# A change to a kernel

A Trainium2 kernel in raw Bass. Each change is traced through the code before it is run; then its result is given, and at the end why.

## The inputs

From the reference program:

~~~python
kernel_name = 'mk_decoder_preln_d4_seqx_r8_a0a6e4'
~~~

The reference program's inputs, by name, type and shape:

~~~text
x: float32 [16, 128, 128]
ctx_1024: float32 [16, 128, 128]
fside_SxS2_0: float32 [128, 128]
L0_attn_W_attn: float32 [128, 384]
L0_attn_W_proj: float32 [128, 128]
L0_xattn_ifgate_w: float32 [16, 384]
L0_xattn_ifgate_b: float32 [16]
L0_xattn_outnorm_w: float32 [128]
L0_ffn_w_gate: float32 [128, 8]
L0_ffn_w_noise: float32 [128, 8]
L0_ffn_Wd: float32 [8, 128, 64]
L0_ffn_bd: float32 [8, 64]
L0_ffn_Wu: float32 [8, 64, 128]
L0_ffn_bu: float32 [8, 128]
L1_attn_rotation_params: float32 [16, 8]
L1_attn_entangle_params: float32 [16, 8]
L1_xattn_ln_g: float32 [128]
L1_xattn_ln_b: float32 [128]
L1_xattn_cln_g: float32 [128]
L1_xattn_cln_b: float32 [128]
L1_xattn_Wq: float32 [128, 1024]
L1_xattn_Wkv: float32 [128, 128]
L1_xattn_Wo: float32 [1024, 128]
L1_xattn_Wff1: float32 [128, 1024]
L1_xattn_Wff2: float32 [512, 128]
L1_ffn_W1: float32 [512, 128]
L1_ffn_b1: float32 [512]
L1_ffn_W2: float32 [128, 512]
L1_ffn_b2: float32 [128]
L1_ffn_scale: float32 []
L2_attn_W_in: float32 [128, 512]
L2_attn_conv_w: float32 [256, 1, 4]
L2_attn_conv_b: float32 [256]
L2_attn_W_x: float32 [256, 96]
L2_attn_W_dt: float32 [64, 256]
L2_attn_b_dt: float32 [256]
L2_attn_A_log: float32 [256, 16]
L2_attn_D_param: float32 [256]
L2_attn_W_out: float32 [256, 128]
L2_xattn_W_q: float32 [128, 1024]
L2_xattn_W_k: float32 [128, 1024]
L2_xattn_W_v: float32 [128, 1024]
L2_xattn_W_out: float32 [1024, 128]
L2_xattn_b_out: float32 [128]
L2_ffn_w_gate: float32 [352, 128]
L2_ffn_w_up: float32 [352, 128]
L2_ffn_w_down: float32 [128, 352]
L3_attn_Wq: float32 [128, 512]
L3_attn_bq: float32 [512]
L3_attn_Wk: float32 [128, 512]
L3_attn_bk: float32 [512]
L3_attn_Wv: float32 [128, 512]
L3_attn_bv: float32 [512]
L3_attn_Wo: float32 [512, 128]
L3_attn_bo: float32 [128]
L3_attn_alpha: float32 [8, 64]
L3_attn_aug_param: float32 [1, 8, 64]
L3_attn_ln_scale: float32 [128]
L3_attn_ln_bias: float32 [128]
L3_xattn_w: float32 [1, 1, 128]
L3_xattn_u: float32 [1, 1, 128]
L3_ffn_gate_w: float32 [14, 128]
L3_ffn_w1: float32 [14, 128, 256]
L3_ffn_b1: float32 [14, 256]
L3_ffn_w2: float32 [14, 256, 128]
L3_ffn_b2: float32 [14, 128]
~~~

## The kernel

This version passes the check below. Parts that the changes do not touch are left out, as marked.

~~~python
from contextlib import ExitStack
import numpy as np
import concourse.bass as bass
from concourse import mybir
from concourse.alu_op_type import AluOpType as ALU
F32 = mybir.dt.float32
BF16 = mybir.dt.bfloat16
U32 = mybir.dt.uint32
I32 = mybir.dt.int32
ACT = mybir.ActivationFunctionType
AX = mybir.AxisListType
P = 128
NB = 16
D = 128
QUAD = 4
NQ = NB // QUAD
TOK = NB * P
QT = QUAD * P
# ... lines 19 to 50 left out
    _, lo, hi = spans(group)[0][name]
# ... lines 52 to 69 left out
class Scope:
    def __init__(self, nc, G, tag):
        self.nc, self.G, self.tag, self.stack, self.sems = nc, G, tag, ExitStack(), []
# ... lines 73 to 78 left out
    def sb(self, name, shape, dt=F32):
        return self.stack.enter_context(self.nc.sbuf_tensor(f"{self.tag}_{name}", shape, dt))
    def sem(self, name):
        handle = self.nc.alloc_semaphore(f"{self.tag}_{name}")
        self.sems.append(handle)
        return handle
# ... lines 85 to 95 left out
    def __init__(self, eng, sem, base=0):
        self.eng, self.sem, self.base, self.n = eng, sem, base, 0
# ... lines 98 to 119 left out
        link = Link(dve, own, (HALF + 6) * half)
# ... lines 121 to 143 left out
        link = Link(pool, own_pool, 5 * half)
# ... lines 145 to 151 left out
def variances(nc, dve, own, done, G, bs, eps, twice, link=None):
    st, both, apart, spread = (G.st[:, bs], *(G.spread[:, n, bs] for n in range(3)))
    link = link or Link(dve, own)
# ... lines 155 to 169 left out
    link = Link(pool, own)
# ... lines 171 to 176 left out
def normal(ops, G, b):
    return ops.tensor_scalar(G.xn[:, b, :], G.x[:, b, :], G.mean[:, b:b + 1], G.rs[:, b:b + 1], ALU.subtract, ALU.mult)
def keep_clock(nc, G, bank, n):
    for _ in range(n):
        nc.tensor.matmul(G.ps[:, bank, :], G.ident_bf[:], G.mask_kq_bf[:].unsqueeze(1).broadcast_to([P, 4, P]), start=True, stop=True)
class Ahead:
    def __init__(self, nc, G, s, first=NB - QUAD, twice=False, eps=1e-5):
        self.nc, self.G, self.first, self.twice, self.eps = nc, G, first, twice, eps
# ... lines 185 to 187 left out
        G.begun = self
# ... lines 189 to 212 left out
        self.nc, self.G, self.first, self.applied, self.twice, self.eps = nc, G, begun.first, begun.applied, begun.twice, begun.eps
# ... lines 214 to 236 left out
    def __init__(self, nc, G, s, weights, banks, gT=None, bT=None):
        self.nc, self.G, self.weights, self.banks, self.gT, self.bT = nc, G, weights, banks, gT, bT
        self.spent, G.spent = G.spent, []
        for handle in G.cleared:
            nc.release_semaphore(handle)
        G.cleared = []
        begun, G.begun = G.begun, None
# ... lines 244 to 251 left out
        nc, G = self.nc, self.G
# ... lines 253 to 259 left out
        nc, G = self.nc, self.G
# ... lines 261 to 268 left out
def layernorm(nc, G, tag, weights, src=None, outT=None, eps=1e-5, gT=None, bT=None, also=None, also_act=None,
              also_pool=None, also_pe=None, fetch=None, more=(), twice=False):
# ... lines 271 to 273 left out
        src, begun, G.begun = (lambda b: G.x[:, b, :]), G.begun, None
    first, G.started = not G.started, True
    spent, G.spent = G.spent, []
    for handle in G.cleared:
        nc.release_semaphore(handle)
    G.cleared = []
# ... lines 280 to 365 left out
def wide_attention(nc, G, cfg, gT=None, bT=None):
# ... lines 367 to 372 left out
    with Scope(nc, G, cfg.tag) as s:
# ... lines 374 to 406 left out
        for D in range(STEPS + 3):
            order += [("out", finished(D))] if finished(D) is not None else []
            order += due(D, 0) + due(D, 1)
        place = {entry: m for m, entry in enumerate(order)}
        made = {entry: n + 1 for n, entry in enumerate(e for e in order if e[0] != "out")}
        per = {kind: sum(name[0] == kind or name == "kv" and kind in "kv" for name in names) for kind in "qkv"}
        rank = {name: sum(other[0] == name[0] for other in names[:names.index(name)]) for name in names}
# ... lines 414 to 547 left out
        def _(act):
# ... lines 549 to 553 left out
            def exponentials(D, n):
                act.wait_ge(maxed, 2 * D + n + 1)
                after(act, turned, 2 * (D - 2) + n + 1)
                after(act, inverted, 2 * (D - 2) + n + 1)
                for g in range(HALF):
                    values = (biased[:, D % 2, n, :] if cfg.bias else S_of(D, n))[:, g * P:(g + 1) * P]
                    ins = nc.scalar.activation(probs[:, D % 2, n, g, :], values, ACT.Exp, bias=neg_max[:, D % 2, n, g:g + 1],
                                               accum_out=row_sum[:, D % 2, n, g:g + 1])
                ins.then_inc(exped, 1)
# ... lines 563 to 679 left out
def narrow_attention(nc, G, tag, w=None, q_scale=None, prepare=None):
# ... lines 681 to 688 left out
    first, G.started = not G.started, True
# ... lines 690 to 980 left out
        self.nc, self.G, self.w = nc, G, G.w["l3_rwkv"]
# ... lines 982 to 996 left out
        nc, G = self.nc, self.G
# ... lines 998 to 1003 left out
        quad = slice(t // 4 * QUAD, (t // 4 + 1) * QUAD)
# ... lines 1005 to 1013 left out
        link = Link(pool, self.zeroed)
# ... lines 1015 to 1020 left out
        nc, G = self.nc, self.G
# ... lines 1022 to 1065 left out
        quad = slice(q * QUAD, (q + 1) * QUAD)
# ... lines 1067 to 1069 left out
        quad = slice(q * QUAD, (q + 1) * QUAD)
# ... lines 1071 to 1091 left out
    LAST = NQ - 1
# ... lines 1093 to 1171 left out
        self.nc, self.G, self.w = nc, G, G.w["l2_mamba"]
# ... lines 1173 to 1184 left out
        nc, G = self.nc, self.G
# ... lines 1186 to 1188 left out
        nc, G, TAPS = self.nc, self.G, self.TAPS
# ... lines 1190 to 1195 left out
        nc, G = self.nc, self.G
# ... lines 1197 to 1200 left out
        nc, G, w, NS = self.nc, self.G, self.w, self.NS
# ... lines 1202 to 1210 left out
        link = Link(dve, self.own)
# ... lines 1212 to 1217 left out
        nc, G = self.nc, self.G
# ... lines 1219 to 1230 left out
def l1_ffn(nc, G, kept):
# ... lines 1232 to 1234 left out
    with Scope(nc, G, "l1_ffn") as s:
# ... lines 1236 to 1242 left out
        placed, biased, prepared, near_set, even_set, rows_made, rows_set, h_made, gelued, z_made, z_set, out_made, added = (
            s.sem(n) for n in ("placed", "biased", "prepared", "near_set", "even_set", "rows_made", "rows_set", "h_made", "gelued",
                               "z_made", "z_set", "out_made", "added"))
# ... lines 1246 to 1423 left out
def l2_xattn(nc, G):
    w = G.w["l2_xattn"]
    with Scope(nc, G, "l2_xattn_in") as s:
        bias = s.sb("bias", [P, 16, P])
        own = s.sem("own")
# ... lines 1429 to 1438 left out
def top_two(nc, dve, own, G, logits, top8, work, gates, n, nb=NB, link=None):
    link = link or Link(dve, own)
# ... lines 1441 to 1444 left out
    same, rank, more, keep = (work[:, j, :, :] for j in range(4))
# ... lines 1446 to 1460 left out
def l0_mlstm_and_moe(nc, G):
# ... lines 1462 to 1467 left out
    PAIRS = NB // 2
    with Scope(nc, G, "l0_mlstm") as s:
# ... lines 1470 to 1491 left out
        (prepared, gates_made, gates_set, logs_set, own, own_pool, rows_set, floor_set, cols_turned,
         cols_set, spread, high_set, high_taken, split_set, q_ready, e_made, s_made, exped, multiplied, summed, o_copied,
         o_turned, o_read, squared, ms_set, rrms_set, evened, added, half_set) = (s.sem(n) for n in (
# ... lines 1495 to 1512 left out
        (n_ready, n_scaled, n_normed, n_turned, n_stored, rated, less_set, less_exped, picked_set, gates_turned, gates_stored,
         m_blank, split3, made, relued, m_multiplied, out_made, m_added, c_normed, c_turned, c_stored) = (s.sem(n) for n in (
# ... lines 1515 to 1547 left out
        quad = lambda q: slice(q * QUAD, (q + 1) * QUAD)
        block = s.block()
        @block.tensor
        def _(pe):
# ... lines 1552 to 1582 left out
            for n, row in enumerate((a_row, neg_m)):
                for q in range(NQ):
                    picked = thrice[:, q, :, :].rearrange("p n k -> p (n k)")
# ... lines 1586 to 1633 left out
            def turn_tokens(q):
                pe.wait_ge(n_normed, QUAD * (q + 1))
                pe.wait_ge(gates_stored, q)
                for j in range(QUAD):
                    mm = nc.tensor.transpose(G.ps[:, N_BANK, j * P:(j + 1) * P], G.xn[:, q * QUAD + j, :], G.c["ident"])
                mm.then_inc(n_turned, 1)
            def rate(q):
                pe.wait_ge(n_stored, q + 1)
                pe.wait_ge(less_set, q)
                for j in range(QUAD):
                    mm = nc.tensor.matmul(l_at(q)[:, j * E:(j + 1) * E], G.xnT[:, q * QUAD + j, :], wm["wg"], start=True, stop=True)
                mm.then_inc(rated, 1)
            def turn_gates(q):
                pe.wait_ge(picked_set, q + 1)
                if q == 0:
                    pe.wait_ge(multiplied, NB)
                for j in range(QUAD):
                    mm = nc.tensor.matmul(G.ps[0:3 * E, N_BANK, j * P:(j + 1) * P], gates3[:, j, :, :].rearrange("p n e -> p (n e)"),
                                          G.ident_bf[:], start=True, stop=True)
                mm.then_inc(gates_turned, 1)
# ... lines 1654 to 1708 left out
        def _(act):
# ... lines 1710 to 1737 left out
            def take_tokens(q):
                act.wait_ge(n_turned, q)
                nc.scalar.copy(G.xnT[:, quad(q), :], heads4(G.ps[:, N_BANK, :])).then_inc(n_stored, 1)
# ... lines 1741 to 1749 left out
            def exponentials(q):
                act.wait_ge(less_set, q + 1)
                nc.scalar.activation(weight[:], less[:], ACT.Exp).then_inc(less_exped, 1)
            def take_gates(q):
                act.wait_ge(gates_turned, q + 1)
                act.wait_ge(m_blank, 1)
                after(act, out_made, q - 1)
                nc.scalar.copy(gatesT3[0:3 * E, q % 2, :], G.ps[0:3 * E, N_BANK, :]).then_inc(gates_stored, 1)
# ... lines 1758 to 1785 left out
        def _(dve):
# ... lines 1787 to 1829 left out
            def normals(q):
                dve.wait_ge(n_scaled, q + 1)
                for b in range(NB)[quad(q)]:
                    normal(nc.vector, G, b).then_inc(n_normed, 1)
# ... lines 1834 to 1941 left out
        def _(pool):
# ... lines 1943 to 1958 left out
            for pair in range(PAIRS):
# ... lines 1960 to 1968 left out
                nc.gpsimd.tensor_tensor(flat, flat, gain[:].unsqueeze(1).broadcast_to([P, 2, D]), ALU.mult).then_inc(evened, 1)
# ... lines 1970 to 1974 left out
def l2_mamba(nc, G, kept):
# ... lines 1976 to 1980 left out
    LAST = NQ * NS - 1
# ... lines 1982 to 1987 left out
    with Scope(nc, G, "l2_mamba") as s:
# ... lines 1989 to 2001 left out
        (zeroed, conv_made, xt_set, xc_set, z_made, zt_set, z_set,
         bc_raw, xd_made, xd_copied, high_set, high_taken, bc_set, dt_made, tanh_set, own, dtx0_set, dtx1_set,
         b_made, b_copied, c_made, c_copied, dA0_set, dA1_set, dBx0_set, dBx1_dve, dBx1_pool, h0_set, h1_set, hc0_set, hc1_set,
         sum0, sum1, skipped, y_set, out_made, added) = (s.sem(n) for n in (
# ... lines 2006 to 2385 left out
    link(v.tensor_reduce(scale, src, AX.X, ALU.max, apply_absolute_value=True))
# ... lines 2387 to 2394 left out
def l2_ffn_and_l3(nc, G):
    wf, w, we = G.w["l2_ffn"], G.w["l3_attn"], G.w["l3_moe"]
    I, IC = 352, [(0, 128), (128, 128), (256, 96)]
    H, DH, CH = 8, 64, 4
    E, EC = 14, 2
    LAST = NQ - 1
    with Scope(nc, G, "l23") as s:
# ... lines 2402 to 2417 left out
        large = s.sb("large", [P, 3 * CH * QT])
        q_sb, qk = (large[:, n * CH * QT:(n + 1) * CH * QT].rearrange("p (c t) -> p c t", c=CH) for n in range(2))
        keep = large[:, 2 * CH * QT:3 * CH * QT].rearrange("p (c b t) -> p c b t", c=CH, b=QUAD)
# ... lines 2421 to 2444 left out
        FIXED, MORE, X = 14, 7, EC * P + EC * D + EC
        TILES, GROUPS, PAIRS = FIXED + MORE, 6, 11
        rows = large[:, 0:2 * TILES * D].rearrange("p (n t d) -> p n t d", n=2, d=D)
        rowsT = s.sb("rowsT", [P, 2, QT])
# ... lines 2449 to 2454 stand in the diff
        place_of, past = s.sb("place_of", [P, QUAD, E]), s.sb("past", [P, QUAD, E])
# ... lines 2456 to 2458 left out
        weight = s.sb("weight", [P, NQ, 2, QUAD])
# ... lines 2460 to 2470 stand in the diff
             "h_turned", "h_copied", "f_made", "f_added", "rows_turned", "w_turned",
             "w_copied"))
        (t_ready, t_scaled, t_normed0, t_normed1, t_turned, t_copied) = (
            s.sem(n) for n in ("t_ready", "t_scaled", "t_normed0", "t_normed1", "t_turned", "t_copied"))
        (own, blank, dec_set, q_made, q_set, qk_set, s_made, s_copied, s_turned, shifted, exped, p_set, p_turned, p_copied,
         v_made, p_made, v_set, fed_set, aug_set, prod_set, o_set, out_made, out_copied, keep_set, var_ready, rstd, applied, added) = (s.sem(n) for n in (
             "own", "blank", "dec_set", "q_made", "q_set", "qk_set", "s_made", "s_copied", "s_turned", "shifted", "exped", "p_set",
             "p_turned", "p_copied", "v_made", "p_made", "v_set", "fed_set", "aug_set", "prod_set", "o_set", "out_made",
             "out_copied", "keep_set", "var_ready", "rstd", "applied", "added"))
        (pool_own, r_ready, r_scaled, shift_set, r_set, r_added, m_ready, m_scaled, m_normed) = (
            s.sem(n) for n in ("pool_own", "r_ready", "r_scaled", "shift_set", "r_set", "r_added",
                               "m_ready", "m_scaled", "m_normed"))
        (m_turned, m_copied, rated, less_max, e_exped, gates_set, gates_turned, gates_copied, h1_made, gelued, y_made, summed,
         bias_made, biased, finished, stored) = (s.sem(n) for n in (
             "m_turned", "m_copied", "rated", "less_max", "e_exped", "gates_set", "gates_turned", "gates_copied", "h1_made",
             "gelued", "y_made", "summed", "bias_made", "biased", "finished", "stored"))
        G.stored = True
# ... lines 2488 to 2490 left out
        LOADS, STORES = ((0, 4), (4, 12), (12, TILES)), ((0, 8), (8, 16), (16, TILES))
        tiles_in = lambda g: range(QUAD * g, min(QUAD * (g + 1), TILES))
        tiles_of_pair = lambda p: range(2 * p, min(2 * p + 2, TILES))
# ... lines 2494 to 2502 left out
        by_tiles = lambda a: a.rearrange("(t p) d -> p t d", p=P)
        block = s.block()
        quad = lambda q: slice(q * QUAD, (q + 1) * QUAD)
# ... lines 2506 to 2509 left out
        def _(sp):
            every = G.aps["l3_moe"][:, E:E + E * X]
            def load_rows(q):
                sp.wait_ge(scattered, 16 * 2 * QUAD * (q + 1))
                after(sp, rows_up, GROUPS * (q - 1))
# ... lines 2515 to 2517 left out
                for lo, hi in LOADS:
                    sp.dma_start(rows[:, q % 2, lo:hi, :], by_tiles(sorted_in[q])[:, lo:hi, :]).then_inc(rows_loaded[lo > 0], 16)
            def load_chosen(q):
                sp.wait_ge(owners_set, q + 1)
# ... lines 2522 to 2524 left out
                for m in range(MORE):
                    e = sp.snap(numbers[m], min_val=0, max_val=E - 1)
                    sp.dma_start(chosen[:, m, :], every[:, bass.ds(e * X, X)]).then_inc(chosen_loaded, 16)
            def store_results(q, part):
                lo, hi = STORES[part]
                sp.wait_ge(y_copied, GROUPS * q + (hi + QUAD - 1) // QUAD)
                sp.dma_start(by_tiles(sorted_out[q])[:, lo:hi, :], results[:, lo:hi, :]).then_inc(results_stored, 16)
            def store(q):
                sp.wait_ge(finished, q + 1)
                sp.dma_start(G.out[:, quad(q), :], G.x[:, quad(q), :]).then_inc(stored, 16)
# ... lines 2535 to 2541 stand in the diff
                store_results(q, 0)
# ... lines 2543 to 2553 left out
        def _(pe):
# ... lines 2555 to 2600 left out
            def project(q, j):
                pe.wait_ge(o_set, CH * (q + 1))
                if j == 0:
# ... lines 2604 to 2607 left out
                    nc.tensor.matmul(G.ps[:, O_BANK[q], :], G.c["ones_row"], w["bo"].unsqueeze(1).broadcast_to([1, QUAD, D]), start=True,
# ... lines 2609 to 2633 left out
            def attend(q):
# ... lines 2635 to 2642 left out
                for c in range(CH):
                    pe.wait_ge(qk_set, CH * q + c + 1)
                    mm = nc.tensor.matmul(G.ps[0:H, S_BANK, :], w["heads"][:, c * H:(c + 1) * H], qk[:, c, :], start=c == 0,
# ... lines 2646 to 2651 stand in the diff
                                          G.c["ident"][0:H, 0:H], start=True, stop=True)
                mm.then_inc(s_turned, 1)
# ... lines 2654 to 2662 stand in the diff
                                          G.ident_bf[:], start=True, stop=True)
                mm.then_inc(p_turned, 1)
                pe.wait_ge(p_copied, q + 1)
                for c in range(CH):
# ... lines 2667 to 2670 left out
                        v(c)
# ... lines 2672 to 2678 stand in the diff
                    gate_up(q + 2, 3)
            def turn_tokens(q):
                pe.wait_ge(m_normed, QUAD * (q + 1))
                after(pe, gates_copied, q)
                for j in range(QUAD):
                    mm = nc.tensor.transpose(G.ps[:, M_BANK, j * P:(j + 1) * P], G.xn[:, q * QUAD + j, :], G.c["ident"])
                mm.then_inc(m_turned, 1)
            def rate(q):
                pe.wait_ge(m_copied, q + 1)
                after(pe, less_max, q)
                after(pe, biased, q // 2 * 2)
                if q == 0:
                    pe.wait_ge(G.loaded["l3_moe"], 16)
                for j in range(QUAD):
                    mm = nc.tensor.matmul(G.ps[:, B_BANK, j * E:(j + 1) * E], G.xnT[:, q * QUAD + j, :], we["gate"], start=True, stop=True)
                mm.then_inc(rated, 1)
            def turn_gates(q):
                pe.wait_ge(gates_set, q + 1)
                pe.wait_ge(placed, q + 1)
                for j in range(QUAD):
                    mm = nc.tensor.transpose(G.ps[0:E, M_BANK, j * P:(j + 1) * P], gates[:, j, :], G.c["ident"])
                mm.then_inc(gates_turned, 1)
            def add_biases(q):
                pe.wait_ge(gates_copied, q + 1)
                pe.wait_ge(less_max, q // 2 * 2 + 2)
                after(pe, biased, q)
                for j in range(QUAD):
                    mm = nc.tensor.matmul(G.ps[:, B_BANK, j * P:(j + 1) * P], gates_one[:, j, :], we["b2"], start=True, stop=True)
                mm.then_inc(bias_made, 1)
            def rank(q):
                pe.wait_ge(picked, q + 1)
                pe.wait_ge(m_copied, q + 1)
                if q == 0:
                    pe.wait_ge(blank, 6)
                flat = picks[:].rearrange("p b e -> p (b e)")
                nc.tensor.matmul(G.ps[:, M_BANK, 0:QUAD * E], upto[:], flat, start=True, stop=False, skip_group_check=True)
                for j in range(QUAD - 1):
                    later = QUAD - 1 - j
                    nc.tensor.matmul(G.ps[:, M_BANK, (j + 1) * E:QUAD * E].rearrange("p (b e) -> p b e", e=E), all_ones[:],
                                     picks[:, j, :].unsqueeze(1).broadcast_to([P, later, E]),
                                     start=False, stop=j == QUAD - 2, skip_group_check=True)
                for j in range(QUAD):
                    mm = nc.tensor.matmul(G.ps[:, M_BANK, QUAD * E:QUAD * E + E], all_ones[:], picks[:, j, :], start=j == 0,
                                          stop=j == QUAD - 1, skip_group_check=True)
                mm.then_inc(ranked, 1)
            def turn_rows(gg):
                q, g = gg // GROUPS, gg % GROUPS
                pe.wait_ge(rows_loaded[g > 0], 16 * (1 if g == 0 else 2) * (q + 1))
# ... lines 2727 to 2731 left out
                mm.then_inc(rows_up, 1)
            def first(n):
                gg, p = group_of(n), n % PAIRS
                pe.wait_ge(rows_copied, gg + 1)
# ... lines 2736 to 2738 left out
                for j, t in enumerate(tiles_of_pair(p)):
                    if t >= FIXED:
                        pe.wait_ge(chosen_loaded, 16 * MORE * (n // PAIRS + 1))
# ... lines 2742 to 2745 left out
            def second(n):
                gg, p = group_of(n), n % PAIRS
                pe.wait_ge(gelued, n + 1)
                if first_pair(gg) == n:
                    after(pe, y_copied, gg - 1)
# ... lines 2751 to 2770 left out
            for q in range(NQ):
# ... lines 2772 to 2778 stand in the diff
            add_biases(0)
# ... lines 2780 to 2785 left out
            rank(1)
            turn_gates(1)
            for n in range(PAIRS * NQ):
                second(n)
                if n + 3 in begun_at:
# ... lines 2791 to 2806 stand in the diff
                act.wait_ge(x_turned, f + 1)
# ... lines 2808 to 2833 left out
            def receptance(q):
                act.wait_ge(shift_set, q + 1)
                after(act, r_added, q)
# ... lines 2837 to 2839 left out
                ins.then_inc(r_set, 1)
            def attend(q):
# ... lines 2842 to 2844 left out
                    nc.scalar.activation(aug[:, c, :], q_sb[:, c, :], ACT.Sigmoid, scale=w["aug"][:, c:c + 1]).then_inc(aug_set, 1)
# ... lines 2846 to 2859 stand in the diff
# ... lines 2860 to 2863 left out
# ... lines 2864 to 2871 stand in the diff
# ... lines 2872 to 2874 left out
            def take_tokens(q):
                act.wait_ge(m_turned, q + 1)
                nc.scalar.copy(G.xnT[:, quad(q), :], heads4(G.ps[:, M_BANK, :])).then_inc(m_copied, 1)
            def exponentials(q):
                act.wait_ge(less_max, q + 1)
                nc.scalar.activation(scores[:], logits[:], ACT.Exp).then_inc(e_exped, 1)
            def take_gates(q):
                act.wait_ge(gates_turned, q + 1)
                after(act, bias_made, q)
                nc.scalar.copy(gates_one[:].rearrange("p b t -> p (b t)"), G.ps[0:E, M_BANK, :]).then_inc(gates_copied, 1)
# ... lines 2885 to 2899 left out
            for q in range(NQ):
                act.wait_ge(rows_turned, q + 1)
                nc.scalar.copy(G.wkv_rows[:, quad(q), :], heads4(G.ps[:, q, :]))
# ... lines 2903 to 2907 left out
# ... lines 2908 to 2914 stand in the diff
# ... lines 2915 to 2917 left out
            take_gates(0)
            take_tokens(1)
            act.wait_ge(G.loaded["l3_moe"], 16)
            exponentials(1)
            for n in range(PAIRS * NQ):
                gelu(n)
                if n == 1:
                    take_out(LAST)
# ... lines 2926 to 2939 stand in the diff
            def constants():
                dve.wait_ge(dec_set, 1)
                dve.wait_ge(blank, 6)
# ... lines 2943 to 2999 left out
            def normals(q):
                dve.wait_ge(t_scaled, q + 1)
                for b in range(NB)[quad(q)][0:2]:
                    normal(nc.vector, G, b).then_inc(t_normed0, 1)
# ... lines 3004 to 3025 left out
            def attended_spreads(q):
                dve.wait_ge(added, q + 1)
                spreads(q, r_ready)
            def received_spreads(q):
                dve.wait_ge(r_added, q + 1)
                spreads(q, m_ready)
# ... lines 3032 to 3059 left out
            def below_max(q):
                dve.wait_ge(rated, q + 1)
                by_row = G.ps[:, B_BANK, 0:QUAD * E].rearrange("p (b e) -> p b e", e=E)
                link(nc.vector.tensor_reduce(total[:], by_row, AX.X, ALU.max))
                nc.vector.tensor_tensor(logits[:], by_row, along(total[:], [P, QUAD, E]), ALU.subtract).then_inc(less_max, 1)
            def best_two(q):
# ... lines 3066 to 3071 left out
                after(dve, ranked, q)
                nc.vector.tensor_copy(picks[:], gates[:]).then_inc(picked, 1)
# ... lines 3074 to 3085 left out
            def weights_of(q):
                link(nc.vector.tensor_tensor(product[:], which[:], gates[:].unsqueeze(1).broadcast_to([P, 2, QUAD, E]), ALU.mult))
                link(nc.vector.tensor_reduce(weight[:, q, :, :], product[:], AX.X, ALU.add))
            def place(q):
                dve.wait_ge(ranked, q + 1)
                upto_here = G.ps[:, M_BANK, 0:QUAD * E].rearrange("p (b e) -> p b e", e=E)
                in_all = G.ps[:, M_BANK, QUAD * E:QUAD * E + E]
                rowwise = lambda a, n: a.unsqueeze(1).broadcast_to([P, n, E])
                link(nc.vector.tensor_tensor(spill[:], along(in_all, [P, E, 3]), we["over"].unsqueeze(1).broadcast_to([P, E, 3]), ALU.is_gt))
                link(nc.vector.tensor_reduce(tiles_of[:], spill[:], AX.X, ALU.add))
                link(nc.vector.tensor_tensor_scan(ends[:], G.ones[:, 0:E], tiles_of[:], 0.0, ALU.mult, ALU.add))
                link(nc.vector.tensor_tensor(jumps[:], ends[:], tiles_of[:], ALU.subtract))
                link(nc.vector.scalar_tensor_tensor(jumps[:], jumps[:], float(P), we["jump"], ALU.mult, ALU.add))
                link.note(nc.vector.scalar_tensor_tensor(past[:], upto_here, float(P), rowwise(jumps[:], QUAD), ALU.is_gt, ALU.mult))
                link(nc.vector.tensor_tensor(place_of[:], upto_here, rowwise(we["first_row"], QUAD), ALU.add))
                link(nc.vector.tensor_tensor(place_of[:], place_of[:], past[:], ALU.add))
                link(nc.vector.tensor_tensor(product[:], which[:], place_of[:].unsqueeze(1).broadcast_to([P, 2, QUAD, E]), ALU.mult))
                link(nc.vector.tensor_reduce(place_f[:], product[:], AX.X, ALU.add))
                nc.vector.tensor_copy(places[:, q, :, :], place_f[:]).then_inc(placed, 1)
# ... lines 3105 to 3110 stand in the diff
                    normal(nc.vector, G, b).then_inc(m_normed, 1)
            def copy_rows(gg):
                dve.wait_ge(rows_up, gg + 1)
# ... lines 3114 to 3116 left out
                nc.vector.tensor_copy(rowsT[:, gg % 2, 0:n], G.ps[:, R_BANK[gg % 2], 0:n]).then_inc(rows_copied, 1)
            def copy_y(gg):
                q, tiles = gg // GROUPS, tiles_in(gg % GROUPS)
                dve.wait_ge(y_made, last_pair(gg) + 1)
                after(dve, results_stored, 16 * len(STORES) * q)
                n = len(tiles)
                nc.vector.tensor_copy(results[:, tiles[0]:tiles[0] + n, :].rearrange("p t d -> p (t d)"),
                                      G.ps[:, Y_BANK[gg % 2], 0:n * P]).then_inc(y_copied, 1)
            def take_biases(q):
                dve.wait_ge(bias_made, q + 1)
# ... lines 3127 to 3133 stand in the diff
                        b = q * QUAD + j
# ... lines 3135 to 3157 left out
            for q in range(NQ):
# ... lines 3159 to 3161 left out
                multiply(q, 0)
# ... lines 3163 to 3168 stand in the diff
                if f < NQ:
# ... lines 3170 to 3172 left out
                    take_steps_off(h_scaled, h_step, h_evened)
# ... lines 3174 to 3190 stand in the diff
                if f == LAST:
# ... lines 3192 to 3201 stand in the diff
                    times_gate(f + 1, 0)
# ... lines 3203 to 3208 left out
                if f + 1 < NQ:
                    times_gate(f + 1, 2)
# ... lines 3211 to 3264 stand in the diff
                    combine(2)
# ... lines 3266 to 3271 left out
        def _(pool):
# ... lines 3273 to 3285 left out
            def attended_normals(q):
# ... lines 3287 to 3289 left out
                for b in range(NB)[quad(q)][2:4]:
                    normal(nc.gpsimd, G, b).then_inc(t_normed1, 1)
# ... lines 3292 to 3299 left out
            def add_out(q):
                mine, row = out[:, q % 2, :, :], lambda a: a.unsqueeze(1).broadcast_to([P, QUAD, D])
# ... lines 3302 to 3305 left out
            def shifts(q):
                mine = shift[:, quad(q)]
                pool.wait_ge(r_ready, q + 1)
                scales(nc, pool, None, r_scaled, G, quad(q), 1e-5, False)
                pool.wait_ge(r_scaled, q + 1)
                link(nc.gpsimd.tensor_tensor(mine, G.mean[:, quad(q)], G.rs[:, quad(q)], ALU.mult))
                nc.gpsimd.tensor_scalar(mine, mine, -1.0, None, ALU.mult).then_inc(shift_set, 1)
            def receive(q):
# ... lines 3314 to 3327 stand in the diff
                if q == 0:
                    pool.wait_ge(empty, 16 * NQ)
                for k in range(2):
                    for j in range(QUAD):
                        nc.gpsimd.indirect_dma_start(sorted_in[q], bass.IndirectOffsetOnAxis(ap=places[:, q, k, j:j + 1], axis=0),
                                                     G.xn[:, q * QUAD + j, :], None).then_inc(scattered, 16)
            def fetch(q):
                pool.wait_ge(results_stored, 16 * len(STORES) * (q + 1))
                after(pool, summed, 2 * QUAD * (q - 1))
# ... lines 3337 to 3344 stand in the diff
            nc.gpsimd.memset(probsT[:], 0.0).then_inc(blank, 1)
            nc.gpsimd.tensor_copy(spread3[:], full(G, "const", "sel_e")).then_inc(blank, 1)
            nc.gpsimd.tensor_scalar(upto[:], G.c["mask_kq"], -1.0, None, ALU.is_ge).then_inc(blank, 1)
# ... lines 3348 to 3351 left out
            for q in range(NQ):
# ... lines 3353 to 3362 stand in the diff
                    out_scale(q - 1)
# ... lines 3364 to 3366 left out
                    attended_normals(f)
# ... lines 3368 to 3375 stand in the diff
                add_aug(q, 3)
                if f == LAST:
# ... lines 3378 to 3392 stand in the diff
            fetch(1)
            fetch(2)
            fetch(3)
def load(nc, G, aps, with_stats):
    s = Scope(nc, G, "load")
    begun = Ahead(nc, G, s, first=NB // 2) if with_stats else None
    exponent = s.sem("exponent")
# ... lines 3400 to 3437 left out
def store(nc, G, out):
    with Scope(nc, G, "store") as s:
        stored = s.sem("stored")
# ... lines 3441 to 3453 left out
        G = State()
        def sb(name, shape, dt=F32):
            return stack.enter_context(nc.sbuf_tensor(name, shape, dt))
        G.x = sb("x", [P, NB, D])
        G.xn = sb("xn", [P, NB, D])
        G.xnT = sb("xnT", [P, NB, P])
        G.ctxT = sb("ctxT", [P, NB, P])
        G.ctx1_flat = sb("ctx1", [P, NB * 8 * 17 + 16])
        G.ctx1 = G.ctx1_flat[:, 0:NB * 8 * 17].rearrange("p (b k) -> p b k", b=NB)
        G.odd_at = G.ctx1_flat[:, 0:TOK]
        G.wkv = sb("wkv", [P, NB, P])
        G.wkv_rows = G.ctxT
        G.aps, G.out = aps, out
        G.st = sb("st", [P, NB, 2, 3])
        G.spread = sb("spread", [P, 3, NB])
        G.mean, G.rs, G.rs2, G.var, G.neg_half = (sb(name, [P, NB]) for name in ("mean", "rs", "rs2", "var", "neg_half"))
        G.ones = sb("ones", [P, 512])
        G.ident_bf = sb("ident_bf", [P, P], BF16)
        G.rows3_bf = sb("rows3_bf", [P, 32], BF16)
        G.mask_qk_bf = sb("mask_qk_bf", [P, P], BF16)
        G.mask_kq_bf = sb("mask_kq_bf", [P, P], BF16)
# ... lines 3475 to 3488 left out
        G.c = G.w["const"]
        G.c["ones_row"] = G.ones[0:1, 0:P]
        G.ps = stack.enter_context(nc.psum_tensor("ps", [P, 8, 512], F32))
# ... lines 3492 to 3600 left out
~~~

## The check

Each version is built for the chip and then run in the instruction-level simulator with its race detector on. The run must end, and the outputs must be finite and agree with the reference within bounds. A version can fail by a data race, a semaphore race, a deadlock, NaN or inf, wrong values, a read of memory that it has not written, or a refusal by the build. The simulator fills memory that was never written with NaN and refuses most reads of bytes that still belong to an earlier tile.

## Change 1, to the kernel above

~~~diff
--- before.py
+++ after.py
@@ -2449,6 +2449,7 @@
         results = wide[:, 0:TILES * D].rearrange("p (t d) -> p t d", d=D)
         fetched = G.ctx1_flat[:, 0:2 * 2 * QT].rearrange("p (n k j d) -> p n k j d", n=2, k=2, d=D)
         chosen = old[:, 0:MORE * X].rearrange("p (t x) -> p t x", x=X)
+        nothing = s.sb("nothing", [P, D])
         upto, all_ones = s.sb("upto", [P, P], BF16), s.sb("all_ones", [P, P], BF16)
         picks = s.sb("picks", [P, QUAD, E], BF16)
         which, product = s.sb("which", [P, 2, QUAD, E]), s.sb("product", [P, 2, QUAD, E])
@@ -2460,11 +2461,10 @@
         places, place_f = s.sb("places", [P, NQ, 2, QUAD], I32), s.sb("place_f", [P, 2, QUAD])
         sorted_in = [nc.dram_tensor(f"sorted_in_{q}", (TILES * P, D), F32, kind="Internal").ap() for q in range(NQ)]
         sorted_out = [nc.dram_tensor(f"sorted_out_{q}", (TILES * P, D), F32, kind="Internal").ap() for q in range(NQ)]
-        (empty, picked, ranked, placed, owners_set, scattered, chosen_loaded, rows_up, rows_copied, y_copied, results_stored,
-         fetched_set) = (s.sem(n) for n in (
+        (empty, picked, ranked, placed, owners_set, scattered, chosen_loaded, rows_up, rows_copied, y_copied, results_stored) = (s.sem(n) for n in (
              "empty", "picked", "ranked", "placed", "owners_set", "scattered", "chosen_loaded", "rows_up", "rows_copied", "y_copied",
-             "results_stored", "fetched_set"))
-        rows_loaded = [s.sem(f"rows_loaded_{k}") for k in range(2)]
+             "results_stored"))
+        rows_loaded, fetched_set = ([s.sem(f"{n}_{k}") for k in range(2)] for n in ("rows_loaded", "fetched_set"))
         (x_evened, x_rounded, x_turned, x_copied, gu_made, gated, h_made, h_evened, h_rounded, h_turned, h_copied, f_made,
          f_added, rows_turned, w_turned, w_copied) = (s.sem(n) for n in (
              "x_evened", "x_rounded", "x_turned", "x_copied", "gu_made", "gated", "h_made", "h_evened", "h_rounded",
@@ -2535,7 +2535,7 @@
             lead.sync(sp)
             sp.wait_ge(blank, 1)
             for q in range(NQ):
-                sp.dma_start(sorted_in[q].rearrange("(p t) d -> p (t d)", p=P), large[:, 0:TILES * D]).then_inc(empty, 16)
+                sp.dma_start(by_tiles(sorted_in[q]), nothing[:].unsqueeze(1).broadcast_to([P, TILES, D])).then_inc(empty, 16)
             load_rows(0)
             load_chosen(0)
             for q in range(NQ):
@@ -2646,6 +2646,8 @@
                                           stop=c == CH - 1)
                 mm.then_inc(s_made, 1)
                 v(1)
+                if q == LAST:
+                    turn_tokens(0)
                 pe.wait_ge(s_copied, q + 1)
                 for j in range(QUAD):
                     mm = nc.tensor.matmul(G.ps[:, T_BANK, j * H:(j + 1) * H], s_row[:, j * P:(j + 1) * P],
@@ -2654,9 +2656,9 @@
                 if q < LAST:
                     down(q + 1)
                 else:
+                    rate(0)
                     for j in range(QUAD):
                         project(q - 1, j)
-                    turn_tokens(0)
                 pe.wait_ge(p_set, q + 1)
                 for j in range(QUAD):
                     mm = nc.tensor.matmul(G.ps[0:3 * H, T_BANK, j * P:(j + 1) * P], probs3[:, j, :, :].rearrange("p n h -> p (n h)"),
@@ -2672,7 +2674,7 @@
                     nc.tensor.matmul(G.ps[:, P_BANK[c % 2], :], spread3[:, c * P:(c + 1) * P], probsT[:],
                                      start=True, stop=True).then_inc(p_made, 1)
                     if (q, c) == (LAST, 1):
-                        rate(0)
+                        rank(0)
                     if c >= 2 and q + 2 < NQ:
                         gate_up(q + 2, c - 1)
                 if q + 2 < NQ:
@@ -2772,7 +2774,6 @@
                 turn_attended(q)
                 queries_keys(q)
                 attend(q)
-            rank(0)
             turn_gates(0)
             turn_tokens(1)
             rate(1)
@@ -2791,16 +2792,16 @@
                     turn_rows(begun_at[n + 3])
                 if n + 2 < PAIRS * NQ:
                     first(n + 2)
-                if n in (10, 20):
-                    turn_tokens(n // 10 + 1)
-                if n in (12, 22):
-                    rate(n // 10 + 1)
-                if n in (16, 25):
-                    rank(n // 10 + 1)
-                if n in (18, 27):
-                    turn_gates(n // 10 + 1)
-                if n in (8, 25, 29):
-                    add_biases({8: 1, 25: 2, 29: 3}[n])
+                if n in (8, 18):
+                    turn_tokens(2 + n // 18)
+                if n in (9, 20):
+                    rate(2 + n // 18)
+                if n in (14, 24):
+                    rank(2 + n // 18)
+                if n in (16, 27):
+                    turn_gates(2 + n // 18)
+                if n in (7, 25, 29):
+                    add_biases({7: 1, 25: 2, 29: 3}[n])
         @block.scalar
         def _(act):
             def take_x(f):
@@ -2846,14 +2847,15 @@
                 act.wait_ge(s_made, q + 1)
                 nc.scalar.copy(s_row[:], G.ps[0:H, S_BANK, :]).then_inc(s_copied, 1)
                 if q == LAST:
+                    take_tokens(0)
                     receptance(q - 2)
                 act.wait_ge(shifted, q + 1)
                 nc.scalar.activation(probs[:], probs[:], ACT.Exp, scale=DH ** -0.5).then_inc(exped, 1)
                 if q < LAST:
                     take_hidden(q + 1)
                 else:
+                    exponentials(0)
                     take_out(q - 1)
-                    take_tokens(0)
                 act.wait_ge(p_turned, q + 1)
                 nc.scalar.copy(probsT[0:3 * H, :], G.ps[0:3 * H, T_BANK, :]).then_inc(p_copied, 1)
                 for c in range(CH):
@@ -2864,8 +2866,6 @@
                     after(act, fed_set, CH * q + max(c - 1, 0))
                     nc.scalar.activation(v_sb[:, c % 2, :], G.ps[:, V_BANK[c % 2], :], ACT.Identity,
                                          bias=fresh_bv[:, c:c + 1], scale=fresh[:, c:c + 1]).then_inc(v_set, 1)
-                    if (q, c) == (LAST, 1):
-                        exponentials(0)
                     if c >= 2 and q + 2 < NQ:
                         silu(q + 2, c - 1)
                 if q + 2 < NQ:
@@ -2908,7 +2908,6 @@
             for j in range(QUAD):
                 silu(1, j)
             act.wait_ge(keep_set, 1)
-            act.wait_ge(empty, 16 * NQ)
             for q in range(NQ):
                 take_attended(q)
                 take_q(q)
@@ -2926,14 +2925,14 @@
                     take_gates(1)
                 if n == 3:
                     receptance(LAST - 1)
-                if n == 9:
+                if n == 13:
                     receptance(LAST)
+                if n in (9, 19):
+                    take_tokens(2 + n // 19)
                 if n in (12, 22):
-                    take_tokens(n // 10 + 1)
-                if n in (14, 24):
-                    exponentials(n // 10 + 1)
-                if n in (20, 28):
-                    take_gates((n + 2) // 10)
+                    exponentials(2 + n // 20)
+                if n in (18, 28):
+                    take_gates(2 + n // 20)
         @block.vector
         def _(dve):
             link = Link(dve, own)
@@ -3105,6 +3104,10 @@
                 link(nc.vector.tensor_tensor(ended[:], rowwise(ends[:], MORE), along(we["turn"], [P, MORE, E]), ALU.is_le))
                 link(nc.vector.tensor_reduce(owner[:], ended[:], AX.X, ALU.add))
                 nc.vector.tensor_scalar(owners[:, q, :], owner[:], E - 1.0, None, ALU.min).then_inc(owners_set, 1)
+            def receive(q):
+                dve.wait_ge(r_set, q + 1)
+                link(nc.vector.tensor_tensor(r[:], r[:], G.wkv_rows[:, quad(q), :], ALU.mult))
+                nc.vector.tensor_tensor(G.x[:, quad(q), :], G.x[:, quad(q), :], r[:], ALU.add).then_inc(r_added, 1)
             def received_here(q):
                 dve.wait_ge(m_scaled, q + 1)
                 for b in range(NB)[quad(q)]:
@@ -3127,7 +3130,7 @@
                 after(dve, scattered, 16 * 2 * QUAD * (q + 1))
                 nc.vector.tensor_tensor(G.xn[:, quad(q), :], G.xn[:, quad(q), :], heads4(G.ps[:, B_BANK, :]), ALU.add).then_inc(biased, 1)
             def combine(q):
-                dve.wait_ge(fetched_set, 16 * 2 * QUAD * (q + 1))
+                dve.wait_ge(fetched_set[q % 2], 16 * 2 * QUAD * (q // 2 + 1))
                 dve.wait_ge(biased, q + 1)
                 for k in range(2):
                     for j in range(QUAD):
@@ -3163,6 +3166,8 @@
                 if f < NQ:
                     hidden_down()
                 multiply(q, 1)
+                if q == LAST:
+                    received_spreads(0)
                 if f < NQ:
                     find_steps(h_scaled, h_step)
                 multiply(q, 2)
@@ -3174,17 +3179,19 @@
                 if q > 1:
                     attended_spreads(q - 2)
                 if q == LAST:
-                    received_spreads(0)
+                    received_here(0)
                 subtract_top(q)
+                if q == LAST:
+                    below_max(0)
                 if 0 < q < LAST:
                     stats(q - 1)
                 shares(q)
                 if f + 1 < NQ:
                     round_x(f + 1)
                 if q == LAST:
+                    best_two(0)
                     stats(q - 1)
-                    below_max(0)
-                    received_spreads(1)
+                    place(0)
                 if f == LAST:
                     add_down(f)
                 scan(q, 0)
@@ -3192,10 +3199,7 @@
                     normals(f)
                 scan(q, 1)
                 if q == LAST:
-                    best_two(0)
-                    weights_of(0)
-                    received_here(1)
-                    place(0)
+                    received_spreads(1)
                 if f < LAST:
                     add_down(f)
                 if f + 1 < NQ:
@@ -3211,54 +3215,58 @@
                     times_gate(f + 1, 3)
                 if q > 0:
                     apply(q - 1)
+            received_here(1)
+            weights_of(0)
             below_max(1)
-            best_two(1)
-            weights_of(1)
+            attended_spreads(2)
             copy_rows(0)
             copy_rows(1)
+            best_two(1)
             place(1)
+            weights_of(1)
             take_biases(0)
             for n in range(PAIRS * NQ):
                 if n + 3 in begun_at:
                     copy_rows(begun_at[n + 3])
                 if n == 2:
-                    attended_spreads(2)
-                if n == 3:
                     stats(LAST)
                 if n == 5:
+                    receive(2)
+                    received_spreads(2)
+                if n == 6:
                     apply(LAST)
-                if n == 7:
-                    received_spreads(2)
                 if n == 8:
-                    attended_spreads(3)
-                if n == 9:
                     received_here(2)
                     take_biases(1)
+                if n == 11:
+                    below_max(2)
+                if n == 12:
+                    attended_spreads(3)
                 if n == 13:
+                    best_two(2)
+                if n == 15:
+                    place(2)
+                    weights_of(2)
+                if n == 16:
+                    receive(3)
                     received_spreads(3)
-                    below_max(2)
-                if n == 14:
+                if n == 18:
                     received_here(3)
-                if n == 15:
-                    best_two(2)
-                    weights_of(2)
-                if n == 17:
-                    place(2)
-                if n == 20:
+                if n == 21:
+                    below_max(3)
+                if n == 22:
+                    best_two(3)
+                if n == 25:
+                    place(3)
+                    weights_of(3)
+                if n == 26:
+                    take_biases(2)
+                if n == 28:
                     combine(0)
                     close(0)
-                if n == 26:
-                    take_biases(2)
-                if n == 23:
-                    below_max(3)
-                if n == 24:
-                    best_two(3)
-                    weights_of(3)
-                if n == 27:
-                    place(3)
                 if n == 33:
                     take_biases(3)
-                if n == 31:
+                if n == 36:
                     combine(1)
                     close(1)
                 if n == 42:
@@ -3314,14 +3322,9 @@
                 pool.wait_ge(r_set, q + 1)
                 link(nc.gpsimd.tensor_tensor(r[:], r[:], G.wkv_rows[:, quad(q), :], ALU.mult))
                 nc.gpsimd.tensor_tensor(G.x[:, quad(q), :], G.x[:, quad(q), :], r[:], ALU.add).then_inc(r_added, 1)
-            def received_normals(q):
+            def received_scales(q):
                 pool.wait_ge(m_ready, q + 1)
                 scales(nc, pool, None, m_scaled, G, quad(q), 1e-5, False)
-                if q > 0:
-                    return
-                pool.wait_ge(m_scaled, q + 1)
-                for b in range(NB)[quad(q)]:
-                    normal(nc.gpsimd, G, b).then_inc(m_normed, 1)
             def scatter(q):
                 pool.wait_ge(placed, q + 1)
                 pool.wait_ge(m_normed, QUAD * (q + 1))
@@ -3337,8 +3340,8 @@
                 for k in range(2):
                     for j in range(QUAD):
                         nc.gpsimd.indirect_dma_start(fetched[:, q % 2, k, j, :], None, sorted_out[q],
-                                                     bass.IndirectOffsetOnAxis(ap=places[:, q, k, j:j + 1], axis=0)).then_inc(fetched_set, 16)
-            nc.gpsimd.memset(large[:, 0:TILES * D], 0.0).then_inc(blank, 1)
+                                                     bass.IndirectOffsetOnAxis(ap=places[:, q, k, j:j + 1], axis=0)).then_inc(fetched_set[q % 2], 16)
+            nc.gpsimd.memset(nothing[:], 0.0).then_inc(blank, 1)
             lead.rest.early(pool, nc.gpsimd, 1)
             nc.gpsimd.memset(all_ones[:], 1.0).then_inc(blank, 1)
             nc.gpsimd.memset(keep[:], 1.0).then_inc(blank, 1)
@@ -3353,10 +3356,10 @@
                 f = q + 1
                 if f < NQ:
                     scale_hidden_up(f)
+                if q == LAST:
+                    received_scales(0)
                 if q > 1:
                     shifts(q - 2)
-                if q == LAST:
-                    received_normals(0)
                 if q == LAST:
                     receive(q - 2)
                 if q > 0:
@@ -3368,8 +3371,8 @@
                 add_aug(q, 0)
                 add_aug(q, 1)
                 if q == LAST:
-                    received_normals(1)
                     scatter(0)
+                    received_scales(1)
                 if f < LAST:
                     attended_normals(f)
                 add_aug(q, 2)
@@ -3378,15 +3381,13 @@
                     receive(0)
                 if q > 0:
                     add_out(q - 1)
+            shifts(2)
             scatter(1)
-            shifts(LAST - 1)
             out_scale(LAST)
-            receive(LAST - 1)
+            received_scales(2)
             add_out(LAST)
-            received_normals(2)
             shifts(LAST)
-            receive(LAST)
-            received_normals(3)
+            received_scales(3)
             scatter(2)
             fetch(0)
             scatter(3)
~~~

### Trace

1. Hunks, in order.
- New SBUF `nothing` [P, D]. `fetched_set` becomes a pair.
- SP fills `sorted_in` from broadcast `nothing` instead of `large`.
- PE in the LAST attend: `turn_tokens(0)` (M_BANK) after `v(1)`, `rate(0)` (B_BANK) before `project(2, j)`, `rank(0)` (M_BANK) at c = 1.
- PE expert loop: new n for tokens, rate, rank, gates and biases.
- ACT: `take_tokens(0)` and `exponentials(0)` earlier, the `empty` wait removed, new n in the loop.
- DVE: new `receive`, `combine` on `fetched_set[q % 2]`, a new order in the LAST pass, after it and in the loop.
- Pool: `received_scales` without normals, fetches on the pair, `nothing` memset, `receive(2)` and `receive(3)` gone, tail reordered.

2. Fill of `sorted_in`. Does SP read zeros? `memset(nothing[:], 0.0).then_inc(blank, 1)` is the first `blank` increment on Pool, and SP has `wait_ge(blank, 1)`. The total stays 6. The source view is [P, 21, 128] with step 0 in the middle; the Trainium skill's DMA page permits a repeated source. The destination `by_tiles` is also [P, 21, 128], each row named once, 128 × 21 rows in all. Scatter still waits `empty` ≥ 64 at q = 0.

3. Removed ACT wait on `empty`. It kept ACT from overwriting `large` while four DMAs read it. Those DMAs now read `nothing`, which has no later writer in print. `large` loses its memset over columns 0:2688. `keep` (4096:6144) has its own memset, and `rows` is filled by `load_rows`. `q_sb` and `qk` are produced per quad. No printed read depended on the zeros. `nothing` adds 512 bytes per partition; the total cannot be formed.

4. LAST pass, entry. DVE `received_spreads(0)` needs `r_added` ≥ 1: Pool `receive(0)` runs at the end of q = 2. Pool `received_scales(0)` then needs `m_ready` 1, issued after `multiply(3, 1)`. Could Pool, now waiting before `shifts(1)`, starve DVE? DVE next has multiplies and `attended_spreads(1)`, needing `added` 2 from q = 2. Then `received_here(0)` needs `m_scaled` 1, which Pool gives before `shifts(1)`. No cycle.

5. LAST pass, scores. PE `turn_tokens(0)` needs `m_normed` 4 from `received_here(0)`, ahead of `subtract_top` in DVE order. ACT copies the scores, then `take_tokens(0)` needs `m_turned` 1. PE waits `s_copied` 4, turns the scores, and `rate(0)` needs `m_copied` 1. DVE subtracts and `below_max(0)` needs `rated` 1. ACT issues `exped` before `exponentials(0)`, so `shares(3)` can run, then `best_two(0)` uses `e_exped` 1. Every producer precedes its consumer.

6. `stats(2)` needs `project(2, j)`, issued after `rate(0)`. `place(0)` needs `ranked` 1, and `rank(0)` sits after p_made of c = 1. Does PE need a LAST scan first? ACT's v_set for c = 0 and c = 1 asks `fed_set` 12, all of earlier quads; c = 2 would ask 13, after the rank. `rank(0)` needs `picked` 1, given before `place(0)`. The waits of the P matmul are left out, but its first two slots at LAST reuse banks from q = 2.

7. Do the earlier PSUM writes hit live banks? `turn_tokens(0)` now precedes PE's `s_copied` wait, and `rate(0)` precedes `project(2, j)`. If M_BANK were S_BANK, or B_BANK were O_BANK[2], this would break. The bank constants are left out, so no fault can be shown; this stays the main risk.

8. Pool `scatter(0)` needs `placed` 1, now before the scans. Pool then runs `received_scales(1)`, needing `m_ready` 2 after `scan(3, 1)`. Could that scan need Pool's `add_aug(3, 2)`? Formerly `place(0)` followed `scan(q, 1)` and Pool waited for it at this same point, so `scan(3, 1)` did not need it. `load_rows(0)` may now start sooner over `large` 0:2688, covering `q_sb` and 640 columns of `qk`. Its remaining waits are left out; `qk` scores are finished before `placed` through `s_made`.

9. After the pass. `received_here(1)` uses `m_scaled` 2. `weights_of(0)` reads `which` and `gates` before `best_two(1)` rewrites them. `product` is reused through `link`. `copy_rows(0)` and `copy_rows(1)` now precede `best_two(1)`. `add_biases(0)` asks `less_max` 2, already given by `below_max(1)`; `turn_rows` is unseen there. If it lay after `rank(1)`, the new order would block, but `rank(1)` and `turn_gates(1)` are printed adjacent to the loop, and the old `copy_rows(1)` preceded `place(1)`, which `turn_gates(1)` awaits. A place before `rank(1)` is consistent.

10. DVE `receive(2)` at n = 5. ACT `receptance(2)` at n = 3 needs `shift_set` 3 and `r_added` 2. Pool `shifts(2)` needs `r_ready` 3 from `attended_spreads(2)`, before the loop. DVE waits `r_set` 3, and `link` orders multiply before add. `r_added` 3 can only follow Pool's two, because `receptance(2)` waited for 2. `receptance(3)` waits for 3 before rewriting `r`. `G.x` of quad 2 is ordered by `added` 3. `received_spreads(2)` waits `r_added` 3, closing the same-engine read.

11. Quad 2. Pool: `shifts(2)`, `scatter(1)`, `out_scale(3)`, `received_scales(2)`; stats at n = 2 and m_ready at n = 5 feed these. DVE n = 8: `received_here(2)`, giving `m_normed` 12 to PE n = 8. `add_biases(1)` at n = 7 feeds `take_biases(1)` at n = 8, so `rate(2)` at n = 9 has `biased` 2. Then DVE 11, ACT 12, DVE 13, PE 14, DVE 15, PE 16, ACT 18 follow in rising n.

12. Quad 3. `attended_spreads(3)` 12, ACT `receptance(3)` 13, DVE `receive(3)` 16, `received_here(3)` 18, PE turn 18. That turn asks `gates_copied` 3; ACT's `take_gates(2)` after gelu(18) supplies it and needs first(18) and `turn_gates(2)`, both issued at PE n = 16. Then ACT 19, PE 20, DVE 21, ACT 22, DVE 22, PE 24, DVE 25, PE 27, ACT 28. `add_biases(2)` at 25 has `less_max` 4; `add_biases(3)` at 29 has `biased` 3 from n = 26. `best_two(3)` rewriting `gates` follows `rated` 4, issued by PE after `turn_gates(2)`, and matmuls complete in order.

13. Expert rows. `scatter(2)` needs `received_scales(3)` (DVE n = 16) and precedes quad 2's rows at pair 22, whose turning begins a few n earlier. `scatter(3)` follows `fetch(0)` and DVE n = 25, before pair 33.

14. `fetched_set`: each fetch adds 128. Slots 0 and 1 expect 128 for q = 0, 1 and 256 for q = 2, 3. `fetch(2)` waits `summed` 8 and `fetch(3)` waits 16, so a slot's next increments start after its `combine`. Each wait has one meaning.

15. Weighing. No printed line gives a fault. The riskiest new access is `turn_tokens(0)` into M_BANK ahead of the score copy; its printed wait is `m_normed` ≥ 4, with bank identity unseen. The removed `empty` wait is closed by the `nothing` source, and the moved DVE receive by `r_set` and `r_added`. The forecast is a pass, with residual risk in bank aliasing and early row loads.

Verdict before the run: it passes the check (chance of passing: 72 in 100).

### Result

The version passed the check.

## Why change 1 passed

A near version failed with a semaphore race:

~~~text
SemaphoreRace: DVE (I-20209) waits for semaphore $175 l23_fetched_set >= 128, which can be met by Pool (I-20583) (incremented it to 16), Pool (I-20586) (incremented it to 32), Pool (I-20589) (incremented it to 48), Pool (I-20592) (incremented it to 64), Pool (I-20595) (incremented it to 80), Pool (I-20598) (incremented it to 96), Pool (I-20601) (incremented it to 112), Pool (I-20604) (incremented it to 128) and also by Pool (I-20601) (incremented it to 112), Pool (I-20604) (incremented it to 128), Pool (I-20634) (incremented it to 144), Pool (I-20637) (incremented it to 160), Pool (I-20640) (incremented it to 176), Pool (I-20643) (incremented it to 192), Pool (I-20646) (incremented it to 208 [cut]
~~~

From that version to this one:

~~~diff
--- before.py
+++ after.py
@@ -2462,9 +2462,8 @@
         sorted_in = [nc.dram_tensor(f"sorted_in_{q}", (TILES * P, D), F32, kind="Internal").ap() for q in range(NQ)]
         sorted_out = [nc.dram_tensor(f"sorted_out_{q}", (TILES * P, D), F32, kind="Internal").ap() for q in range(NQ)]
-        (empty, picked, ranked, placed, owners_set, scattered, chosen_loaded, rows_up, rows_copied, y_copied, results_stored,
-         fetched_set) = (s.sem(n) for n in (
+        (empty, picked, ranked, placed, owners_set, scattered, chosen_loaded, rows_up, rows_copied, y_copied, results_stored) = (s.sem(n) for n in (
              "empty", "picked", "ranked", "placed", "owners_set", "scattered", "chosen_loaded", "rows_up", "rows_copied", "y_copied",
-             "results_stored", "fetched_set"))
-        rows_loaded = [s.sem(f"rows_loaded_{k}") for k in range(2)]
+             "results_stored"))
+        rows_loaded, fetched_set = ([s.sem(f"{n}_{k}") for k in range(2)] for n in ("rows_loaded", "fetched_set"))
         (x_evened, x_rounded, x_turned, x_copied, gu_made, gated, h_made, h_evened, h_rounded, h_turned, h_copied, f_made,
          f_added, rows_turned, w_turned, w_copied) = (s.sem(n) for n in (
@@ -3132,5 +3131,5 @@
                 nc.vector.tensor_tensor(G.xn[:, quad(q), :], G.xn[:, quad(q), :], heads4(G.ps[:, B_BANK, :]), ALU.add).then_inc(biased, 1)
             def combine(q):
-                dve.wait_ge(fetched_set, 16 * 2 * QUAD * (q + 1))
+                dve.wait_ge(fetched_set[q % 2], 16 * 2 * QUAD * (q // 2 + 1))
                 dve.wait_ge(biased, q + 1)
                 for k in range(2):
@@ -3342,5 +3341,5 @@
                     for j in range(QUAD):
                         nc.gpsimd.indirect_dma_start(fetched[:, q % 2, k, j, :], None, sorted_out[q],
-                                                     bass.IndirectOffsetOnAxis(ap=places[:, q, k, j:j + 1], axis=0)).then_inc(fetched_set, 16)
+                                                     bass.IndirectOffsetOnAxis(ap=places[:, q, k, j:j + 1], axis=0)).then_inc(fetched_set[q % 2], 16)
             nc.gpsimd.memset(nothing[:], 0.0).then_inc(blank, 1)
             lead.rest.early(pool, nc.gpsimd, 1)
~~~

The easiest place to break was the completion count of the fetches. `combine(0)` moved from n = 20 to n = 28. `fetch(1)` waits `results_stored` ≥ 96, so its last store waits `y_copied` ≥ 12, and that copy waits for pair 21. With `combine(0)` at n = 20, DVE issued its wait before that copy (likely, as the line calling `copy_y` is left out), so one shared `fetched_set` was safe. At n = 28 the eight DMAs of `fetch(1)` can already be in flight.

The near version kept one semaphore. Its message shows the wait ≥ 128 met by increments to 128 from I-20583 through I-20604, and also by a set that includes I-20634 onward (likely `fetch(1)`). The DMA page states the rule: two DMAs in flight that share a semaphore can fill each other's count.

Here `fetched_set[q % 2]` separates quads 0 and 1, with targets 128 and 128, then 256 and 256. Within one slot, `after(pool, summed, 2 * QUAD * (q - 1))` holds `fetch(2)` for 8 and `fetch(3)` for 16, so the next increments come after the earlier `combine` (its `summed` increments are left out).

The trace in hindsight. Step 14 decided it. It recounts correctly: 8 × 16 = 128 per fetch, with `summed` at 8 and 16 ahead of the reuse of a slot. It did not say why the split became necessary: `combine(0)` now sits behind the copy of pair 21.

Step 7 rests on left-out bank constants, step 6 on left-out waits before the P matmul, step 8 on the left-out waits of the row load, and step 9 on an inferred place for `turn_rows`. The pass settles all four for the checker: no conflict, race or deadlock was reported. It settles nothing for the chip, which was not run.

To carry over. When a consumer's wait on a DMA semaphore is moved later, find what used to hold back the next batch's increments; if the move removes that order and nothing orders those increments after the ones the wait counts, give each batch in flight its own semaphore and check what gates the reuse of each.
